# Reordering start-up DMAs on the sync queue, first-layer weights and edge-window store, and the edge-attribute split on GpSimd

A Trainium2 kernel in raw Bass, reviewed for correctness before it was run.

## The reference

~~~python
import numpy as np
import jax
import jax.numpy as jnp
def _softmax(x, axis=-1):
    return jax.nn.softmax(x, axis=axis)
def _gelu(x):
    return jax.nn.gelu(x, approximate=True)
def _silu(x):
    return jax.nn.silu(x)
def _sigmoid(x):
    return jax.nn.sigmoid(x)
def _layernorm(x, axis=-1, eps=1e-05):
    m = jnp.mean(x, axis=axis, keepdims=True)
    v = jnp.var(x, axis=axis, keepdims=True)
    return (x - m) / jnp.sqrt(v + eps)
def _scatter_add(tgt, idx, src, axis=0):
    return tgt.at[idx].add(src)
def _segment_sum(src, seg, n):
    return jax.ops.segment_sum(src, seg, n)
kernel_name = 'mk_gnn_preln_d4_gnn_r32_470e0b'
def setup_inputs(seed: int=0):
    np.random.seed(seed)
    _w = jnp.asarray
    def _rec_inputs():
        import jax
        import jax.numpy as jnp
        _gk = jax.random.key(seed)
        x = -0.000202 + 1 * jax.random.normal(jax.random.fold_in(_gk, 1), (3125, 128), jnp.float32)
        _s = jax.random.randint(jax.random.fold_in(_gk, 2), (25000,), 0, 3125, jnp.int32)
        _d = jax.random.randint(jax.random.fold_in(_gk, 3), (25000,), 0, 3125, jnp.int32)
        _loop = jnp.arange(3125, dtype=jnp.int32)
        src = jnp.concatenate([_s, _d, _loop])
        dst = jnp.concatenate([_d, _s, _loop])
        _o = jnp.argsort(dst, stable=True)
        src = src[_o]
        dst = dst[_o]
        edge_attr_2 = -0.000414295 + 0.999828 * jax.random.normal(jax.random.fold_in(_gk, 12), (53125, 2), jnp.float32)
        edge_weight = jax.random.uniform(jax.random.fold_in(_gk, 14), (53125,), jnp.float32, 0.0, 0.999998)
        return (x, src, dst, edge_attr_2, edge_weight)
    x, src, dst, edge_attr_2, edge_weight = _rec_inputs()
    def _L0_gnn_setup():
        import jax, jax.numpy as jnp
        import numpy as np
        N_NODES = 50000
        N_EDGES = 25000
        IN_DIM = 128
        OUT_DIM = 128
        EDGE_DIM = 2
        LN_EPS = 1e-05
        key = jax.random.key(seed)
        ks = jax.random.split(key, 8)
        s = lambda fan_in: 1.0 / np.sqrt(fan_in)
        x = jax.random.normal(ks[0], (N_NODES, IN_DIM), dtype=jnp.float32)
        edge_attr = jax.random.normal(ks[1], (N_EDGES, EDGE_DIM), dtype=jnp.float32)
        mW1 = jax.random.normal(ks[2], (2 * IN_DIM + EDGE_DIM, OUT_DIM), dtype=jnp.float32) * s(2 * IN_DIM + EDGE_DIM)
        mb1 = jnp.zeros((OUT_DIM,), jnp.float32)
        mW2 = jax.random.normal(ks[3], (OUT_DIM, OUT_DIM), dtype=jnp.float32) * s(OUT_DIM)
        mb2 = jnp.zeros((OUT_DIM,), jnp.float32)
        uW1 = jax.random.normal(ks[4], (IN_DIM + OUT_DIM, OUT_DIM), dtype=jnp.float32) * s(IN_DIM + OUT_DIM)
        ub1 = jnp.zeros((OUT_DIM,), jnp.float32)
        uW2 = jax.random.normal(ks[5], (OUT_DIM, OUT_DIM), dtype=jnp.float32) * s(OUT_DIM)
        ub2 = jnp.zeros((OUT_DIM,), jnp.float32)
        gamma = jnp.ones((OUT_DIM,), jnp.float32)
        beta = jnp.zeros((OUT_DIM,), jnp.float32)
        edge_index = jax.random.randint(ks[6], (2, N_EDGES), 0, N_NODES, dtype=jnp.int64 if jax.config.jax_enable_x64 else jnp.int32)
        return {'x': x, 'edge_attr': edge_attr, 'mW1': mW1, 'mb1': mb1, 'mW2': mW2, 'mb2': mb2, 'uW1': uW1, 'ub1': ub1, 'uW2': uW2, 'ub2': ub2, 'gamma': gamma, 'beta': beta, 'edge_index': edge_index}
    _L0_gnn_all = _L0_gnn_setup()
    _L0_gnn_in = {k: v for k, v in _L0_gnn_all.items() if k in ('mW1', 'mb1', 'mW2', 'mb2', 'uW1', 'ub1', 'uW2', 'ub2', 'gamma', 'beta')}
    del _L0_gnn_all
    def _L1_gnn_setup():
        import jax, jax.numpy as jnp
        import numpy as np
        N_NODES = 50000
        N_EDGES = 25000
        D_IN = 128
        D_OUT = 128
        key = jax.random.key(seed)
        k1, k2, k3, k4, k5 = jax.random.split(key, 5)
        shape_features = jax.random.normal(k1, (N_NODES, D_IN), dtype=jnp.float32)
        edge_src = jax.random.randint(k2, (N_EDGES,), 0, N_NODES, dtype=jnp.int64)
        edge_dst = jax.random.randint(k3, (N_EDGES,), 0, N_NODES, dtype=jnp.int64)
        limit = 0.1 * np.sqrt(6.0 / (D_IN + D_OUT))
        W1 = jax.random.uniform(k4, (D_IN, D_OUT), dtype=jnp.float32, minval=-limit, maxval=limit)
        W2 = jax.random.uniform(k5, (D_IN, D_OUT), dtype=jnp.float32, minval=-limit, maxval=limit)
        b1 = jnp.zeros((D_OUT,), dtype=jnp.float32)
        b2 = jnp.zeros((D_OUT,), dtype=jnp.float32)
        return {'shape_features': shape_features, 'edge_src': edge_src, 'edge_dst': edge_dst, 'W1': W1, 'b1': b1, 'W2': W2, 'b2': b2}
    _L1_gnn_all = _L1_gnn_setup()
    _L1_gnn_in = {k: v for k, v in _L1_gnn_all.items() if k in ('W1', 'b1', 'W2', 'b2')}
    del _L1_gnn_all
    def _L2_gnn_setup():
        import jax, jax.numpy as jnp
        import numpy as np
        N = 3125
        E = 18750
        D_IN = 128
        D_OUT = 128
        key = jax.random.key(seed)
        k1, k2, k3, k4 = jax.random.split(key, 4)
        x = jax.random.normal(k1, (N, D_IN), dtype=jnp.float32)
        edge_index = jax.random.randint(k2, (2, E), 0, N, dtype=jnp.int64)
        edge_weight = jax.random.uniform(k3, (E,), dtype=jnp.float32)
        W = jax.random.normal(k4, (D_IN, D_OUT), dtype=jnp.float32) / np.sqrt(D_IN)
        bias = jnp.zeros((D_OUT,), dtype=jnp.float32)
        return {'x': x, 'edge_index': edge_index, 'edge_weight': edge_weight, 'W': W, 'bias': bias}
    _L2_gnn_all = _L2_gnn_setup()
    _L2_gnn_in = {k: v for k, v in _L2_gnn_all.items() if k in ('W', 'bias')}
    del _L2_gnn_all
    def _L3_gnn_setup():
        import jax, jax.numpy as jnp
        import numpy as np
        N_NODES = 50000
        D_FEAT = 128
        N_EDGES = 18750
        ALPHA = 0.1
        def _appnp_k1(x, edge_index):
            n = x.shape[0]
            loops = jnp.arange(n, dtype=edge_index.dtype)
            src = jnp.concatenate([edge_index[0], loops])
            dst = jnp.concatenate([edge_index[1], loops])
            ones = jnp.ones(src.shape[0], dtype=x.dtype)
            deg = jax.ops.segment_sum(ones, dst, num_segments=n)
            dinv = jnp.where(deg > 0, jax.lax.rsqrt(deg), 0.0)
            norm = dinv[src] * dinv[dst]
            agg = jax.ops.segment_sum(x[src] * norm[:, None], dst, num_segments=n)
            return (1.0 - ALPHA) * agg + ALPHA * x
        key = jax.random.key(seed)
        k1, k2 = jax.random.split(key)
        x = jax.random.normal(k1, (N_NODES, D_FEAT), dtype=jnp.float32)
        edge_index = jax.random.randint(k2, (2, N_EDGES), 0, N_NODES, dtype=jnp.int64)
        return {'x': x, 'edge_index': edge_index}
    _L3_gnn_all = _L3_gnn_setup()
    _L3_gnn_in = {k: v for k, v in _L3_gnn_all.items() if k in ()}
    del _L3_gnn_all
    return {'x': x, 'src': src, 'dst': dst, 'edge_attr_2': edge_attr_2, 'edge_weight': edge_weight, 'L0_gnn_mW1': _L0_gnn_in['mW1'], 'L0_gnn_mb1': _L0_gnn_in['mb1'], 'L0_gnn_mW2': _L0_gnn_in['mW2'], 'L0_gnn_mb2': _L0_gnn_in['mb2'], 'L0_gnn_uW1': _L0_gnn_in['uW1'], 'L0_gnn_ub1': _L0_gnn_in['ub1'], 'L0_gnn_uW2': _L0_gnn_in['uW2'], 'L0_gnn_ub2': _L0_gnn_in['ub2'], 'L0_gnn_gamma': _L0_gnn_in['gamma'], 'L0_gnn_beta': _L0_gnn_in['beta'], 'L1_gnn_W1': _L1_gnn_in['W1'], 'L1_gnn_b1': _L1_gnn_in['b1'], 'L1_gnn_W2': _L1_gnn_in['W2'], 'L1_gnn_b2': _L1_gnn_in['b2'], 'L2_gnn_W': _L2_gnn_in['W'], 'L2_gnn_bias': _L2_gnn_in['bias']}
def reference(x, src, dst, edge_attr_2, edge_weight, L0_gnn_mW1, L0_gnn_mb1, L0_gnn_mW2, L0_gnn_mb2, L0_gnn_uW1, L0_gnn_ub1, L0_gnn_uW2, L0_gnn_ub2, L0_gnn_gamma, L0_gnn_beta, L1_gnn_W1, L1_gnn_b1, L1_gnn_W2, L1_gnn_b2, L2_gnn_W, L2_gnn_bias):
    import jax
    import jax.numpy as jnp
    def _L0_gnn_ref(x, edge_attr, mW1, mb1, mW2, mb2, uW1, ub1, uW2, ub2, gamma, beta, edge_index):
        import jax, jax.numpy as jnp
        import numpy as np
        N_NODES = 50000
        N_EDGES = 25000
        IN_DIM = 128
        OUT_DIM = 128
        EDGE_DIM = 2
        LN_EPS = 1e-05
        num_nodes = x.shape[0]
        src, dst = (edge_index[0], edge_index[1])
        msg_in = jnp.concatenate([x[src], x[dst], edge_attr], axis=-1)
        msgs = jnp.maximum(msg_in @ mW1 + mb1, 0.0) @ mW2 + mb2
        agg = jax.ops.segment_sum(msgs, dst, num_segments=num_nodes)
        cnt = jax.ops.segment_sum(jnp.ones((dst.shape[0],), x.dtype), dst, num_segments=num_nodes)
        agg = agg / jnp.clip(cnt, 1.0)[:, None]
        upd_in = jnp.concatenate([x, agg], axis=-1)
        upd = jnp.maximum(upd_in @ uW1 + ub1, 0.0) @ uW2 + ub2
        upd = upd + x
        mu = jnp.mean(upd, axis=-1, keepdims=True)
        var = jnp.mean(jnp.square(upd - mu), axis=-1, keepdims=True)
        return (upd - mu) * jax.lax.rsqrt(var + LN_EPS) * gamma + beta
    def _L1_gnn_ref(shape_features, edge_src, edge_dst, W1, b1, W2, b2):
        import jax, jax.numpy as jnp
        import numpy as np
        N_NODES = 50000
        N_EDGES = 25000
        D_IN = 128
        D_OUT = 128
        gathered = shape_features[edge_src]
        aggr = jax.ops.segment_sum(gathered, edge_dst, num_segments=shape_features.shape[0])
        out = shape_features @ W1 + b1 + (aggr @ W2 + b2)
        return out
    def _L2_gnn_ref(x, edge_index, edge_weight, W, bias):
        import jax, jax.numpy as jnp
        import numpy as np
        N = 3125
        E = 18750
        D_IN = 128
        D_OUT = 128
        n = x.shape[0]
        loop = jnp.arange(n, dtype=edge_index.dtype)
        row = jnp.concatenate([edge_index[0], loop])
        col = jnp.concatenate([edge_index[1], loop])
        ew = jnp.concatenate([edge_weight, jnp.ones((n,), dtype=x.dtype)])
        deg = jax.ops.segment_sum(ew, col, num_segments=n)
        dinv = jnp.where(deg > 0, jax.lax.rsqrt(deg), 0.0)
        norm = dinv[row] * ew * dinv[col]
        xw = x @ W
        msgs = norm[:, None] * xw[row]
        out = jax.ops.segment_sum(msgs, col, num_segments=n)
        return out + bias
    def _L3_gnn_ref(x, edge_index):
        import jax, jax.numpy as jnp
        import numpy as np
        N_NODES = 50000
        D_FEAT = 128
        N_EDGES = 18750
        ALPHA = 0.1
        def _appnp_k1(x, edge_index):
            n = x.shape[0]
            loops = jnp.arange(n, dtype=edge_index.dtype)
            src = jnp.concatenate([edge_index[0], loops])
            dst = jnp.concatenate([edge_index[1], loops])
            ones = jnp.ones(src.shape[0], dtype=x.dtype)
            deg = jax.ops.segment_sum(ones, dst, num_segments=n)
            dinv = jnp.where(deg > 0, jax.lax.rsqrt(deg), 0.0)
            norm = dinv[src] * dinv[dst]
            agg = jax.ops.segment_sum(x[src] * norm[:, None], dst, num_segments=n)
            return (1.0 - ALPHA) * agg + ALPHA * x
        h = _appnp_k1(x, edge_index)
        return x + jax.nn.relu(h)
    edge_index = jnp.stack([src, dst])
    h = jnp.maximum(_layernorm(x, axis=-1), 0.0)
    x = x + _L0_gnn_ref(h, edge_attr_2, L0_gnn_mW1, L0_gnn_mb1, L0_gnn_mW2, L0_gnn_mb2, L0_gnn_uW1, L0_gnn_ub1, L0_gnn_uW2, L0_gnn_ub2, L0_gnn_gamma, L0_gnn_beta, edge_index)
    h = jnp.maximum(_layernorm(x, axis=-1), 0.0)
    x = x + _L1_gnn_ref(h, src, dst, L1_gnn_W1, L1_gnn_b1, L1_gnn_W2, L1_gnn_b2)
    h = jnp.maximum(_layernorm(x, axis=-1), 0.0)
    x = x + _L2_gnn_ref(h, edge_index, edge_weight, L2_gnn_W, L2_gnn_bias)
    h = jnp.maximum(_layernorm(x, axis=-1), 0.0)
    x = x + _L3_gnn_ref(h, edge_index)
    return x
_drawn_inputs = setup_inputs
def setup_inputs(seed=0):
    import zlib
    import numpy as np
    out = dict(_drawn_inputs(seed))
    spreads = {'L0_gnn_mb1': (0.0, 0.425),
     'L0_gnn_mb2': (0.0, 0.1),
     'L0_gnn_ub1': (0.0, 0.1),
     'L0_gnn_ub2': (0.0, 0.1),
     'L0_gnn_gamma': (1.0, 0.2),
     'L0_gnn_beta': (0.0, 0.1),
     'L1_gnn_b1': (0.0, 0.1),
     'L1_gnn_b2': (0.0, 0.1),
     'L2_gnn_bias': (0.0, 0.1)}
    factors = {'edge_attr_2': 8.0}
    for name, (base, spread) in spreads.items():
        noise = np.random.default_rng([zlib.crc32(name.encode()), seed]).standard_normal(out[name].shape)
        drawn = base * np.exp(spread * noise) if base else spread * noise
        out[name] = jnp.asarray(drawn.astype(out[name].dtype))
    for name, factor in factors.items():
        out[name] = (out[name] * factor).astype(out[name].dtype)
    return out
~~~

## The kernel before

This version passed the check below.

Parts that the change does not touch are left out, as marked.

~~~python
import concourse.bass as bass
from concourse import mybir
from contextlib import ExitStack
def gnn_kernel(nc, x_in, src_in, dst_in, ea_in, ew_in, mW1, mb1, mW2, mb2, uW1, ub1, uW2, ub2,
               gamma, beta, W1, b1, W2, b2, W3, b3, out):
    fp32, bf16 = mybir.dt.float32, mybir.dt.bfloat16
    i32, u32, u8 = mybir.dt.int32, mybir.dt.uint32, mybir.dt.uint8
    fp32r = mybir.dt.float32r
    ALU = mybir.AluOpType
    ACT = mybir.ActivationFunctionType
    AX = mybir.AxisListType
    N, D = x_in.shape
    E = src_in.shape[0]
    EPS = 1e-5
    TINY = 2.0 ** -116
    NT = -(-N // 128)
    NP = NT * 128
    NR = N - (NT - 1) * 128
    NC = -(-NT // 4)
    TILES = [list(range(4 * j, min(4 * j + 4, NT))) for j in range(NC)]
    PARTS = 3
    QE = 512
    NQ = -(-E // QE)
    HALO = QE + 112
    QR = E - (NQ - 1) * QE
    QA = NQ // 16 * 16
    PAD_DST = 3135
    WIN = 125
    assert N <= PAD_DST < NP and NQ == 104 and QA == 96
    def first(q):
        return max(0, 30 * q + (q >> 3) - 47)
    assert first(NQ - 1) + 128 <= NP
    GROUPS = 7
    NBLK = GROUPS * 128
    STEPS = NP // 32
    CB = 8
    NW = CB // 2
    KCOLS = 4 * NT
    KBASE = -120
    ROWS16 = NQ * 32
    UC = 16
    assert KBASE + KCOLS < 0 and NBLK >= 8 * STEPS
    LAG = 4
    assert STEPS + LAG == NQ
    PIECES = [[t, t + 1] for t in range(0, NT - 3, 2)] + [list(range(NT - 3, NT))]
    NPC = len(PIECES)
    IN_SWEEP = NPC - 1
    PW = 256
    BEGIN = 57
    APART = 4
    def complete(t):
        return min(q for q in range(NQ) if q + 1 == NQ or first(q + 1) >= 128 * (t + 1))
    SLOT = {}
# ... lines 54 to 58 left out
    GT = 5
    NG = NT // GT
    GROUPS_1 = NG * NC
    assert NG * GT == NT
    P_tab = nc.dram_tensor("p_rows", [NP, D], fp32).ap()
    win_tab = nc.dram_tensor("edge_windows", [ROWS16, 256], i32).ap()
    dst_row = nc.dram_tensor("dst_row", [NQ, QE], bf16).ap()
    ea_rows = nc.dram_tensor("ea_rows", [2, NQ * QE], fp32).ap()
    cnt_tab = nc.dram_tensor("count_blocks", [STEPS, 128, 32 * NT], u8).ap()
    w_tab = nc.dram_tensor("weight_blocks", [STEPS, 128, 32 * NT], fp32).ap()
    deg_tab = nc.dram_tensor("degrees", [4, 4 * NBLK], fp32).ap()
    Q_tab = nc.dram_tensor("q_rows", [NP, D], fp32).ap()
    row_tabs = {s: nc.dram_tensor(f"rows_{s}", [NP, D], fp32).ap() for s in (2, 3, 4)}
    ctx = ExitStack()
    with ctx:
        def sb(name, shape, dt=fp32):
            return ctx.enter_context(nc.sbuf_tensor(name, shape, dt))
        def sem(name):
            return ctx.enter_context(nc.semaphore(name))
# ... lines 78 to 80 left out
        ST = sb("ST", [128, NP])
        with nc.sbuf_tensor("parts", [128, NT, 2, D], fp32r) as Hr:
# ... lines 83 to 116 left out
        ones = onesr[:, 0:1]
        w_m1 = sb("w_m1", [128, 2, D])
        w_m2 = sb("w_m2", [128, D])
        w_u1 = sb("w_u1", [128, 2, D])
# ... lines 121 to 129 left out
        with nc.sbuf_tensor("wide_a", [128, GT, 512], fp32r) as wide_a:
# ... lines 131 to 147 left out
        NWT = 17
        CON = 13
        RING = 3
        with nc.sbuf_tensor("wide_room", [128, RING * UC * 32 * NT // 2], fp32r) as wide_room:
# ... lines 152 to 158 left out
        GS, QS, TS, RS, OS, OUTS, SETS = 6, 6, 4, 3, 3, 4, 3
        LEAD = 4
# ... lines 161 to 164 left out
        G = carve(GS * 4 * D).rearrange("p (k c d) -> p k c d", k=GS, c=4)
# ... lines 166 to 174 left out
        R = g3_flat[:, 0:RS * 4 * D].rearrange("p (k c d) -> p k c d", k=RS, c=4)
# ... lines 176 to 182 left out
        CW = UC * 8 * NT
        room_c = [room[:, k * CW:k * CW + CW].bitcast(u8).rearrange("p (u h c) -> p u h c", u=UC, h=NT) for k in range(3)]
        F = 3
        count_bufs = room_c + [first_c]
        AT_C = {1: (F, 0, 1, 2, F, 2, F), 3: (F, 2, 1, 0, F, 2, 1)}
# ... lines 188 to 196 left out
        pw = early[0:NQ, QE:QE + 2 * HALO].rearrange("p (e f) -> p e f", f=2)
        pw_i = early[0:NQ, QE:QE + 2 * HALO].bitcast(i32)
        AT = QE + 2 * HALO
        ea_l = early[0:NQ, AT:AT + 2 * QE]
        ea_r = early[0:NQ, AT + 2 * QE:AT + 4 * QE].rearrange("p (i e) -> p i e", i=2)
        dst_b = early[0:NQ, AT + 4 * QE:AT + 4 * QE + QE // 2].bitcast(bf16)
        assert AT + 5 * QE <= 2 * NW * (KCOLS * (1 + PARTS) + 128) + 3 * 32 * NT
        Pst = G
        WE = GROUPS * 128
# ... lines 206 to 213 left out
        NCH = 4 * NQ
# ... lines 215 to 231 left out
        ps = ctx.enter_context(nc.psum_tensor("ps", [128, 8 * 512], fp32))
# ... lines 233 to 247 left out
        s_w = sem("weights_of_edges_loaded")
        s_ea = sem("ea_loaded")
        s_xc = [sem(f"x_loaded_{k}") for k in range(3)]
        s_wt = sem("weights_loaded")
        s_q125 = sem("window_tail_loaded")
        s_dve = sem("dve_chain")
# ... lines 254 to 258 left out
        s_lg = sem("last_dst_in_psum")
        s_pk = sem("edges_packed")
        s_pst = sem("edge_windows_stored")
        s_sidx = sem("windows_known")
        s_win = sem("windows_gathered")
        s_dr = sem("dst_in_window")
        s_drs = sem("dst_row_stored")
        s_eap = sem("ea_split")
        s_eas = sem("ea_rows_stored")
        s_srcf = sem("src_as_float")
# ... lines 269 to 285 left out
        LN = range(5)
# ... lines 287 to 290 left out
        STAGES = ["T0", "P", "Q", "A", "U", "V", "T1", "O1", "T2", "O2", "O3"]
        mm = {n: sem(f"{n}_done") for n in STAGES}
        ev = {n: sem(f"{n}_read") for n in STAGES}
        s_pt = sem("p_rows_stored")
        s_gat = [sem(f"gathered_{k}") for k in range(GS)]
        s_row = [sem(f"dst_spread_{k}") for k in range(TS // 2)]
# ... lines 297 to 366 left out
        ORDER = {1: [0, 1, 2, 3, 5, 6, 7, 4] + list(range(8, GROUPS_1)), 3: list(range(GROUPS_1))}
        place = {s: {m: n for n, m in enumerate(ORDER[s])} for s in ORDER}
        def widener(s, m):
            if m < (8 if s == 1 else 4) or m % NG == 2:
                return "POOL"
            return "DVE" if m % NG % 2 else "ACT"
        WIDE_SEM = {"POOL": s_con, "DVE": s_wd, "ACT": s_wa}
        def widened(s, m):
            by = widener(s, m)
            of = [(1, n) for n in ORDER[1] if widener(1, n) == by] + [(3, n) for n in ORDER[3] if widener(3, n) == by]
            at = of.index((s, m)) + 1
            return WIDE_SEM[by], (CON if by == "POOL" else 0) + at
        def all_multiplied(s, j):
            return max(place[s][NG * j + i] for i in range(NG)) + 1
        def widen(eng, s, m, copy):
            j, i, n = m // NG, m % NG, place[s][m]
            c = chunk_steps(j)[1]
            if s == 1 and j == 0:
                eng.wait_ge(s_lst, 16)
            else:
                eng.wait_ge(*landed(s, j, 0))
            if n >= 4:
                eng.wait_ge(s_den[s], n - 3)
            of = count_bufs[AT_C[s][j]][:, 0:c, GT * i:GT * i + GT, :].rearrange("p u h c -> p h u c")
            to = wide[n % 4][:, :, 0:32 * c].rearrange("p h (u c) -> p h u c", c=32)
            return copy(to, of)
        def chunk_steps(j):
            return UC * j, min(UC, STEPS - UC * j)
        LOADS = [(1, j, 0) for j in range(1, NC)]
        LOADS += [(2, j, half) for j in range(NC) for half in range(2)][:2 * NC - 1]
        LOADS += [(3, j, 0) for j in range(NC)]
        def landed(*load):
            n = LOADS.index(load)
            return s_ld[n % RING], 32 * (NPC // RING) + 16 * (n // RING + 1)
        NLOADS = 3 + 3 * (-(-(E // 128) // 64)) + 3
        def windows_of(a):
            return bass.AP(a.tensor, a.offset, [list(a.ap[0]), [32, 32], [1, 256]])
        def x_of(j):
            return (s_xc[0], 16) if j == 0 else (s_xc[1], 32) if j < 3 else (s_xc[2], 16 * (NC - 3))
        def load_degrees(eng, r):
            if r == 0:
                eng.wait_ge(s_dst4, 64)
            else:
                eng.dma_start(invb, deg_tab[2:3, 0:NP].to_broadcast([128, NP])).then_inc(s_dld, 16)
                eng.dma_start(aggT, deg_tab[3:4, 0:NP].to_broadcast([128, NP])).then_inc(s_dld, 16)
            for k in range(2):
                eng.dma_start(deg_r[:, k, :], deg_tab[k, 0:NP].rearrange("(t p) -> t p", p=128)).then_inc(s_dld, 16)
        def inv_of(g):
            at = PW * (g % 3) if g < IN_SWEEP else 0
            return inv_p[:, at:at + 128 * len(PIECES[g])]
        def cnt_of(g):
            at = PW * (g % 3) if g < IN_SWEEP else 0
            return cnt_p[:, at:at + 128 * len(PIECES[g])]
        @block.sync
        def _(sp):
            for j in range(NC - 1):
                sp.dma_start(x[:, 4 * j:4 * j + 4, :],
                             x_in[512 * j:512 * j + 512, :].rearrange("(t p) d -> p t d", p=128)).then_inc(x_of(j)[0], 16)
            sp.wait_ge(s_pad, 5)
            sp.dma_start(x[0:NR, NT - 1, :], x_in[128 * (NT - 1):N, :]).then_inc(x_of(NC - 1)[0], 16)
            for k in range(2):
                sp.dma_start(w_m1[:, k, :], mW1[k * D:k * D + D, :]).then_inc(s_wt, 16)
            for q0, q1 in ((1, QA + 1), (QA + 1, NQ)):
                sp.dma_start(prev_i[q0:q1, :], bass.AP(dst_in.tensor, q0 * QE - 2, [[QE, q1 - q0], [1, 2]]))\
                    .then_inc(s_prev, 16)
            flat = ea_in.rearrange("e i -> (e i)")
            sp.dma_start(ea_l[0:QA, :], flat[0:QA * 2 * QE].rearrange("(p e) -> p e", e=2 * QE)).then_inc(s_ea, 16)
            sp.wait_ge(s_pad, 7)
            sp.dma_start(ea_l[QA:NQ - 1, :],
                         flat[QA * 2 * QE:(NQ - 1) * 2 * QE].rearrange("(p e) -> p e", e=2 * QE)).then_inc(s_ea, 16)
            sp.dma_start(ea_l[NQ - 1:NQ, 0:2 * QR],
                         flat[(NQ - 1) * 2 * QE:2 * E].rearrange("(a e) -> a e", a=1)).then_inc(s_ea, 16)
            sp.wait_ge(s_pk, 2)
            for q0, q1 in ((0, QA), (QA, NQ)):
                sp.dma_start(win_tab[32 * q0:32 * q1, :].rearrange("(q j) c -> q j c", j=32), windows_of(pw_i[q0:q1, :]))\
                    .then_inc(s_pst, 16)
            sp.dma_start(mb2r[:, :], mb2.rearrange("(a p) -> a p", a=1)).then_inc(s_q125, 16)
            for k in range(QS):
                sp.dma_start(Qr[WIN + 1:128, k, :], mW1[2 * D:2 * D + 2, :]).then_inc(s_q125, 16)
                sp.dma_start(Qr[WIN:WIN + 1, k, :], mb1.rearrange("(a d) -> a d", a=1)).then_inc(s_q125, 16)
            sp.wait_ge(s_dr, 2)
            sp.dma_start(dst_row, dst_b).then_inc(s_drs, 16)
            sp.wait_ge(s_eap, 1)
            sp.dma_start(ea_rows.rearrange("i (q e) -> q i e", e=QE), ea_r).then_inc(s_eas, 16)
            def rows_of_two(q):
                k = q // 2 % (TS // 2)
                sp.dma_start(row_bc[:, 2 * k:2 * k + 2, :],
                             bass.AP(dst_row.tensor, q * QE, [[0, 128], [QE, 2], [1, QE]])).then_inc(s_row[k], 16)
                sp.dma_start(sT[WIN + 1:128, 2 * k:2 * k + 2, :],
                             ea_rows[:, q * QE:(q + 2) * QE].rearrange("i (k e) -> i k e", k=2)).then_inc(s_ear[k], 16)
            def piece_degrees(g):
                n, k = 128 * len(PIECES[g]), g % 3
                at = cols_at(PIECES[g])
                if g >= 3:
                    sp.wait_ge(ev["A"], g - 2 if g < IN_SWEEP else IN_SWEEP)
                sp.dma_start(inv_of(g), deg_tab[2:3, at].to_broadcast([128, n])).then_inc(s_ld[k], 16)
                sp.dma_start(cnt_of(g), deg_tab[0:1, at]).then_inc(s_ld[k], 16)
            sp.wait_ge(s_drs, 16)
            sp.wait_ge(s_eas, 16)
            for q in range(0, TS, 2):
                rows_of_two(q)
            loads = [(w_m2[:, :], mW2), (w_u1[:, 0, :], uW1[0:D, :]), (w_u1[:, 1, :], uW1[D:2 * D, :]),
                     (w_u2[:, :], uW2), (w_11[:, :], W1), (w_12[:, :], W2), (w_3[:, :], W3),
                     (cols[:, 0:1], mb2.rearrange("(p a) -> p a", a=1)),
                     (cols[:, 1:2], ub1.rearrange("(p a) -> p a", a=1))]
            for slot, v in ((B_U2, ub2), (B_GA, gamma), (B_BE, beta), (B_L1, b1), (B_L1B, b2), (B_L2, b3)):
                loads.append((bc[:, slot, :], v.rearrange("(a d) -> a d", a=1).to_broadcast([128, D])))
            assert len(loads) == NWT - 2
            for q in range(NQ):
                if 0 <= q - 8 < len(loads):
                    to, of = loads[q - 8]
                    sp.dma_start(to, of).then_inc(s_wt, 16)
                if q % 2 == 1 and q + TS < NQ:
                    sp.wait_ge(s_pre, q + 1)
                    sp.wait_ge(s_sT, q + 1)
                    rows_of_two(q - 1 + TS)
                if q == 49:
                    sp.wait_ge(s_deg, 4)
                    for k in range(4):
                        sp.dma_start(deg_tab[k, :].rearrange("(g p w) -> p g w", g=GROUPS, w=4), degw[:, k, :, :])\
                            .then_inc(s_dst4, 16)
                if q == 30:
                    for k in range(OUTS // 2):
                        sp.wait_ge(s_cst[k], 16 * (UC // OUTS))
                    sp.dma_start(first_c[:, :, :, :].rearrange("p u h c -> p u (h c)"),
                                 cnt_tab[0:UC, :, :].rearrange("u p c -> p u c")).then_inc(s_lst, 16)
                if q == 52:
                    load_degrees(sp, 0)
                    for g in range(3):
                        piece_degrees(g)
                if q > BEGIN and (q - BEGIN) % APART == 2 and 3 <= (q - BEGIN) // APART + 3 < IN_SWEEP:
                    piece_degrees((q - BEGIN) // APART + 3)
                if q == BEGIN + APART * IN_SWEEP - 1:
                    piece_degrees(IN_SWEEP)
                u = q - LAG
                if u >= 0 and u % 2 == 1:
                    k = u // 2 % (OUTS // 2)
                    sp.wait_ge(s_cev, 2 * (u + 1))
                    sp.dma_start(cnt_tab[u - 1:u + 1, :, :].rearrange("u p c -> p u c"),
                                 cnt_out[:, 2 * k:2 * k + 2, :, :].rearrange("p u h c -> p u (h c)")).then_inc(s_cst[k], 16)
                    sp.wait_ge(s_wev, 2 * (u + 1))
                    sp.dma_start(w_tab[u - 1:u + 1, :, :].rearrange("u p c -> p u c"),
                                 w_out[:, 2 * k:2 * k + 2, :, :].rearrange("p u h c -> p u (h c)")).then_inc(s_wst[k], 16)
            def wait_widened(s, j):
                for i in range(NG):
                    sp.wait_ge(*widened(s, NG * j + i))
            def load_counts(s, j):
                u0, c = chunk_steps(j)
                sp.dma_start(count_bufs[AT_C[s][j]][:, 0:c, :, :].rearrange("p u h c -> p u (h c)"),
                             cnt_tab[u0:u0 + c, :, :].rearrange("u p c -> p u c")).then_inc(landed(s, j, 0)[0], 16)
            def load_weights(j, half):
                u0 = UC * j + UC // 2 * half
                c = min(UC // 2, STEPS - u0)
                n = 2 * j + half
                if n == 0:
                    wait_widened(1, 1)
                    wait_widened(1, 2)
# ... lines 524 to 571 left out
            with sp.Else():
# ... lines 573 to 576 left out
                for i in range(2):
                    sp.dma_start(z_wc[:, i, :], mW1[2 * D + i:2 * D + i + 1, :].to_broadcast([128, D])).then_inc(z_ld, 16)
                sp.dma_start(z_mb, mb1.rearrange("(a d) -> a d", a=1).to_broadcast([128, D])).then_inc(z_ld, 16)
                whole_c = E // 128
# ... lines 581 to 587 left out
                        .then_inc(z_ld, 16)
                some = E - 128 * whole_c
                for to, of in ((z_dsti, dst_in), (z_w, ew_in)):
                    sp.dma_start(to[0:some, whole_c:whole_c + 1], of[128 * whole_c:E].rearrange("(p c) -> p c", c=1))\
                        .then_inc(z_ld, 16)
                sp.dma_start(z_ea[0:some, whole_c, :], ea_in[128 * whole_c:E, :]).then_inc(z_ld, 16)
                for j in range(NC):
                    c = 4 if j < NC - 1 else NT - 4 * (NC - 1)
                    sp.wait_ge(ev["Q"], j + 1)
                    sp.dma_start(Q_tab[512 * j:512 * j + 128 * c, :].rearrange("(t p) d -> p t d", p=128),
                                 z_st[:, j % 2, 0:128 * c].rearrange("p (t d) -> p t d", d=D)).then_inc(z_qst, 16)
                sp.wait_ge(z_deg, 2)
                sp.dma_start(deg_tab[0:1, 0:NP], ST[0:1, :]).then_inc(s_dst4, 16)
                sp.dma_start(deg_tab[1:2, 0:NP], ST[1:2, :]).then_inc(s_dst4, 16)
                sp.dma_start(deg_tab[2:3, 0:NP], invb[0:1, :]).then_inc(s_dst4, 16)
                sp.dma_start(deg_tab[3:4, 0:NP], aggT[0:1, :]).then_inc(s_dst4, 16)
                sp.wait_ge(s_dst4, 128)
                load_degrees(sp, 1)
                for s, tile, ready in ((2, h, s_rows[2]), (3, h, s_rows[3]), (4, g3, s_rows[4])):
                    sp.wait_ge(ready, seen(s, 1, NC - 1))
                    sp.dma_start(row_tabs[s].rearrange("(t p) d -> p t d", p=128), tile[:, :, :])\
                        .then_inc(z_kst, 16)
                store_out(1)
        @block.gpsimd
        def _(pool):
            links = [0]
            def link(ins):
                links[0] += 1
                ins.then_inc(s_pool, 1)
                pool.wait_ge(s_pool, links[0])
            def count_up(to, pattern, base=0, step=0):
                return pool.iota(to, pattern=pattern, base=base, channel_multiplier=step,
                                 allow_small_or_imprecise_dtypes=True)
            count_up(pio[:, :], [[0, 1]], step=1).then_inc(s_con, 1)
            count_up(pio_i[:, :], [[0, 1]], step=1).then_inc(s_con, 1)
            pool.memset(eps[:, :], EPS).then_inc(s_con, 1)
            link(pool.memset(ident[:, :], 0.0))
            pool.affine_select(out=ident[:, :], in_=ident[:, :], compare_op=ALU.not_equal, fill=1.0, base=0,
                               pattern=[[-1, 128]], channel_multiplier=1).then_inc(s_con, 1)
            count_up(thr[:, :], [[512, GROUPS]], step=4).then_inc(s_con, 1)
            count_up(iota[:, :], [[1, 128]]).then_inc(s_con, 1)
            pool.memset(onesr[:, :], 1.0).then_inc(s_con, 1)
            pool.memset(whole[:, :], 0.0).then_inc(s_con, 1)
            def normed_rows(j):
                pool.wait_ge(s_norm[0], j + 1)
                for t in TILES[j]:
                    last = pool.tensor_scalar(h[:, t, :], x[:, t, :], rs[:, t:t + 1], nb[:, t:t + 1], ALU.mult, ALU.add)
                last.then_inc(s_rows[0], 1)
            count_up(T_c, [[4, NBLK]]).then_inc(s_con, 1)
            for j in range(2):
                normed_rows(j)
            pool.wait_ge(s_w, 48)
            pool.tensor_copy(pw[:, :, 1], w_l).then_inc(s_pk, 1)
            for j in range(2, NC):
                normed_rows(j)
            count_up(npio[:, :], [[0, 1]], step=-1).then_inc(s_con, 1)
            count_up(iota_k[:, :, :], [[1, KCOLS], [0, 2]], base=KBASE).then_inc(s_con, 1)
            count_up(iota_l[:, :, :], [[1, 128], [0, 2]]).then_inc(s_con, 1)
            pool.memset(zerob[:, :], 0.0).then_inc(s_con, 1)
            pool.wait_ge(s_ea, 48)
            pool.tensor_copy(ea_r, ea_l.rearrange("p (e i) -> p i e", i=2)).then_inc(s_eap, 1)
            def rows_at(to, table, at):
                return pool.indirect_dma_start(to, None, table, bass.IndirectOffsetOnAxis(ap=at, axis=0))
            pool.wait_ge(s_edE, 1)
            pool.wait_ge(s_pt, 16 * NC)
            for q in range(NQ):
                if q >= GS:
                    pool.wait_ge(s_pre, q - GS + 1)
                for c in range(4):
                    rows_at(G[:, q % GS, c, :], P_tab, idx[:, q, c:c + 1]).then_inc(s_gat[q % GS], 16)
                if q == 2:
                    pool.wait_ge(s_pst, 32)
                    pool.wait_ge(s_sidx, 1)
                    for g in range(GROUPS):
                        rows_at(win_i[:, g, :, :].rearrange("p e f -> p (e f)"), win_tab, sidx[:, g:g + 1])\
                            .then_inc(s_win, 16)
            def widen_group(s, m):
                widen(pool, s, m, pool.tensor_copy).then_inc(s_con, 1)
            def lo_part(j):
                pool.wait_ge(s_hi, NPC + j + 1)
                pool.tensor_tensor(tiles_of(Hr[:, :, 1, :], j), tiles_of(g3, j), tiles_of(hi_read, j), ALU.subtract)\
                    .then_inc(s_lo, 1)
            pool.wait_ge(s_oh, NQ)
            pool.wait_ge(s_bop, STEPS)
            widen_group(1, 0)
            pool.wait_ge(s_pre, NQ)
            widen_group(1, 1)
            widen_group(1, 2)
            for k in range(OUTS // 2):
                pool.wait_ge(s_cst[k], stored_blocks())
            for m in (3, 5, 6, 7, 4):
                widen_group(1, m)
            for m in range(8, GROUPS_1):
                if widener(1, m) == "POOL":
                    widen_group(1, m)
            for j in range(4):
                lo_part(j)
            pool.wait_ge(s_den[1], GROUPS_1)
            widen_group(3, 0)
            pool.wait_ge(s_den[2], 2 * NC - 3)
            widen_group(3, 1)
            pool.wait_ge(s_den[2], 2 * NC - 2)
            widen_group(3, 2)
            widen_group(3, 3)
            lo_part(4)
            for m in range(4, GROUPS_1):
                if widener(3, m) == "POOL":
                    widen_group(3, m)
            pool.wait_ge(s_flag, 1)
            flag = pool.value_load(flag_i[0:1, 0:1], min_val=0, max_val=1)
            with pool.If(flag > 0):
                pool.sem_inc(z_set, 1)
            with pool.Else():
                pool.wait_ge(s_out, 16 * NC)
                count_up(z_iota, [[1, NP]]).then_inc(z_set, 1)
                pool.wait_ge(z_ld, 16 * NLOADS)
                flat_idx = idx[:, :, :].rearrange("p q c -> p (q c)")
                for s in (1, 2, 3, 4):
                    if s == 1:
                        pool.wait_ge(z_qst, 16 * NC)
                        pool.wait_ge(s_pt, 32 * NC)
                    else:
                        pool.wait_ge(z_kst, 16 * (s - 1))
# ... lines 711 to 720 left out
        def _(act):
# ... lines 722 to 729 left out
            for tile, array, arrived in edges_in:
                act.dma_start(tile[0:QA, 0:HALO], bass.AP(array.tensor, 0, [[QE, QA], [1, HALO]])).then_inc(arrived, 16)
            for n, (tile, array, arrived) in enumerate(edges_in):
                act.wait_ge(s_pad, n + 1)
                act.dma_start(tile[QA:NQ - 1, 0:HALO], bass.AP(array.tensor, QA * QE, [[QE, NQ - 1 - QA], [1, HALO]]))\
                    .then_inc(arrived, 16)
                act.dma_start(tile[NQ - 1:NQ, 0:QR],
# ... lines 737 to 759 left out
            def store_P_again(j):
                act.wait_ge(s_pt, 16 * (NC + j))
                to = rest[:, j % 2, 0:width(j)]
                act.wait_ge(mm["P"], NC + j + 1)
                act.activation(to, bank(6 + j % 2, width(j)), ACT.Copy).then_inc(ev["P"], 1)
                act.wait_ge(ev["P"], NC + j + 1)
                act.dma_start(P_tab[512 * j:512 * j + width(j), :].rearrange("(t p) d -> p t d", p=128),
                              to.rearrange("p (t d) -> p t d", d=D)).then_inc(s_pt, 16)
            root(0, 0)(0)
            root(0, 0)(1)
            def store_P(j):
                act.wait_ge(ev["P"], j + 1)
                act.dma_start(P_tab[512 * j:512 * j + width(j), :].rearrange("(t p) d -> p t d", p=128),
                              P_row(j)[:, 0:width(j)].rearrange("p (t d) -> p t d", d=D)).then_inc(s_pt, 16)
            for j in range(NC):
                read_T0(0)(j)
# ... lines 776 to 974 left out
        def _(dve):
            links = [0]
            def link(ins):
                links[0] += 1
                ins.then_inc(s_dve, 1)
                dve.wait_ge(s_dve, links[0])
            dve.memset(src_l[QA:NQ, :], 0).then_inc(s_pad, 1)
            dve.memset(dst_l[QA:NQ, :], PAD_DST).then_inc(s_pad, 1)
            dve.memset(w_l[QA:NQ, :], 0.0).then_inc(s_pad, 1)
            dve.memset(prev_i[0:1, :], -1).then_inc(s_pad, 1)
            dve.memset(x[:, NT - 1, :], 0.0).then_inc(s_pad, 1)
# ... lines 986 to 1010 left out
            dve.memset(sT[96:128, :, :], 1.0).then_inc(s_pad, 1)
            dve.memset(ea_l[QA:NQ, :], 0.0).then_inc(s_pad, 1)
            dve.wait_ge(s_con, 2)
            link(dve.tensor_single_scalar(q8_i[:, :], pio_i[:, :], 3, ALU.arith_shift_right))
# ... lines 1015 to 1026 left out
            dve.wait_ge(s_srcf, 1)
            dve.scalar_tensor_tensor(pw_i.rearrange("p (e f) -> p e f", f=2)[:, :, 0], dst_f, 4096.0, src_f,
                                     ALU.mult, ALU.add).then_inc(s_pk, 1)
            norm(0, 0)(1)
            for j in range(2, NC):
# ... lines 1032 to 1055 left out
            dve.tensor_tensor(whole[0:NQ, 1:2], span[0:NQ, 2:3], span[0:NQ, 3:4], ALU.add)
            dve.wait_ge(s_pk, 2)
            dve.memset(ST[:, :], 0.0).then_inc(s_zero, 1)
            def windows_begin():
# ... lines 1060 to 1155 left out
            def bias_h0(r):
                dve.wait_ge(s_wt, 16 * NWT)
                dve.wait_ge(mm["T0"], (r + 1) * NC)
                dve.scalar_tensor_tensor(h[:, :, :], h[:, :, :], 0.0, bias_of(B_U2, NT), ALU.max, ALU.add).then_inc(s_x0, 1)
# ... lines 1160 to 1395 left out
                    dve.tensor_scalar(z_R, z_R, 0.0, None, ALU.max).then_inc(z_rdy, 1)
                bias_h0(1)
                bias_x(B_BE)
                layer0(1)
                with dve.Fori(0, NCH) as c:
                    onehot_all(2, c)
                    dve.wait_ge(z_gat[2], c * 16 + 16)
                    dve.tensor_copy(z_R, z_G[:, 0, :]).then_inc(z_rdy, 1)
                layer1(1)
                with dve.Fori(0, NCH) as c:
                    onehot_all(3, c)
                    dve.wait_ge(z_gat[3], c * 16 + 16)
                    dve.tensor_scalar(z_R, z_G[:, 0, :], z_w[:, bass.ds(c, 1)], None, ALU.mult).then_inc(z_rdy, 1)
                layer2(1)
                with dve.Fori(0, NCH) as c:
                    onehot_all(4, c)
                    dve.wait_ge(z_gat[4], c * 16 + 16)
                    dve.tensor_copy(z_R, z_G[:, 0, :]).then_inc(z_rdy, 1)
                layer3(1)
        @block.tensor
        def _(pe):
            def transposes(to, source, tiles):
                for n, t in enumerate(tiles):
                    last = pe.transpose(ps[:, to + 128 * n:to + 128 * n + 128], source[:, t, :], ident[:, :])
                return last
            def last_dst():
                pe.wait_ge(s_of, 1)
                for g in range(GROUPS):
                    last = pe.matmul(bank(0)[:, 33 * g:33 * g + 33], T_b[0:NQ, 128 * g:128 * g + 128], last16[0:NQ, :],
                                     start=True, stop=True)
                last.then_inc(s_lg, 1)
            def edges(n, array, ready):
                pe.wait_ge(ready, 1)
                for c in range(4):
                    last = pe.transpose(ps[:, 512 * n + NQ * c:512 * n + NQ * (c + 1)],
                                        array[:, 128 * c:128 * c + 128], ident[0:NQ, 0:NQ])
                last.then_inc(s_edT, 1)
            def make_T0(r):
                def stage(j):
                    pe.wait_ge(s_rows[0], r * NC + j + 1)
                    if j >= 2:
                        pe.wait_ge(ev["T0"], r * NC + j - 1)
                    transposes(512 * (4 + j % 2), h, TILES[j]).then_inc(mm["T0"], 1)
                return stage
            def node_rows(stage_name, r, weights):
                def stage(j):
                    pe.wait_ge(ev["T0"], r * NC + j + 1)
                    if j >= 2:
                        pe.wait_ge(ev[stage_name], r * NC + j - 1)
                    for k, t in enumerate(TILES[j]):
                        last = pe.matmul(bank(6 + j % 2)[:, 128 * k:128 * k + 128], hT[:, 128 * t:128 * t + 128],
                                         weights, start=True, stop=True)
                    last.then_inc(mm[stage_name], 1)
                return stage
            pe.wait_ge(s_con, 4)
            pe.wait_ge(s_wt, 32)
            make_P = node_rows("P", 0, w_m1[:, 0, :])
            for j in range(NC):
                make_T0(0)(j)
                if j:
                    make_P(j - 1)
                if j == NC - 2:
                    edges(2, src_f, s_srcf)
                    edges(1, dst_r, s_dr)
            make_P(NC - 1)
            last_dst()
            def q_window(n):
                at = first(n)
                pe.matmul(q_bank(n), hT[:, at:at + 128], w_m1[:, 1, :], start=True, stop=True).then_inc(s_Qmm, 1)
            def pre(n):
                if n == 0:
                    pe.wait_ge(s_q125, 32 * QS + 16)
                pe.wait_ge(s_gat[n % GS], 64 * (n // GS + 1))
                pe.wait_ge(s_ear[n // 2 % (TS // 2)], 16 * (n // TS + 1))
                pe.wait_ge(s_sT, n + 1)
                pe.wait_ge(s_Qr, n + 1)
                if n >= 2:
                    pe.wait_ge(s_R, n - 1)
                for c in range(4):
                    to = bank(n % 2)[:, 128 * c:128 * c + 128]
                    pe.matmul(to, ident[:, :], G[:, n % GS, c, :], start=True, stop=False)
                    last = pe.matmul(to, sT[:, n % TS, 128 * c:128 * c + 128], Qr[:, n % QS, :], start=False, stop=True)
                last.then_inc(s_pre, 1)
            def seg(n):
                pe.wait_ge(s_R, n + 1)
                pe.wait_ge(s_oh, n + 1)
                if n >= 2:
                    pe.wait_ge(s_add, n - 1)
                pe.wait_ge(s_Qr, min(max(n - 1, 0) + LEAD, NQ))
                if n - 2 in SLOT:
                    name, g = SLOT[n - 2]
                    pe.wait_ge(ev[name], g + 1)
                for c in range(4):
                    last = pe.matmul(bank(2 + n % 2, 128), R[:, n % RS, c, :], oh[:, n % OS, c, :],
                                     start=c == 0, stop=c == 3)
                last.then_inc(s_seg, 1)
            def blocks(u, hh):
                if hh == 0:
                    pe.wait_ge(s_bop, u + 1)
                    if u == 0:
                        pe.wait_ge(s_kev, 3)
                        pe.wait_ge(s_flag, 1)
                if u >= 1:
                    pe.wait_ge(s_cev, 2 * u + hh - 1)
                    pe.wait_ge(s_wev, 2 * u + hh - 1)
                k = u % SETS
                for b in range(NW):
                    i, t = (NW * hh + b) // 2, b % 2
                    lo, to = sta[:, k, i, :, t], block_out(hh)[:, b, 0:2 * KCOLS]
                    pe.matmul(to.rearrange("p (a c) -> p a c", a=2), lo, mov[:, k, 0:2, i, :, t], start=True, stop=False)
                    for a in range(1, PARTS):
                        weighed = pe.matmul(to[:, KCOLS:2 * KCOLS], lo, mov[:, k, 1 + a, i, :, t],
                                            start=False, stop=a == PARTS - 1)
                weighed.then_inc(s_wmm, 1)
            def keys(n, of, b):
# ... lines 1511 to 1537 left out
            for q in range(NQ):
# ... lines 1539 to 1551 left out
                if q == 40:
                    pe.wait_ge(s_wt, 16 * NWT)
                u = q - LAG
                if u >= 0:
# ... lines 1556 to 1693 left out
            with pe.Else():
                pe.wait_ge(s_out, 16 * NC)
                pipeline((0, make_T0(1)), (1, node_rows("P", 1, w_m1[:, 0, :])))
                def make_Q(j):
                    pe.wait_ge(ev["P"], 2 * NC)
                    node_rows("Q", 0, w_m1[:, 1, :])(j)
                pipeline((0, make_Q))
                pe.sem_inc(z_mm, 1)
# ... lines 1702 to 1727 left out
_INS = ['x', 'src', 'dst', 'edge_attr_2', 'edge_weight', 'L0_gnn_mW1', 'L0_gnn_mb1', 'L0_gnn_mW2', 'L0_gnn_mb2',
        'L0_gnn_uW1', 'L0_gnn_ub1', 'L0_gnn_uW2', 'L0_gnn_ub2', 'L0_gnn_gamma', 'L0_gnn_beta', 'L1_gnn_W1',
        'L1_gnn_b1', 'L1_gnn_W2', 'L1_gnn_b2', 'L2_gnn_W', 'L2_gnn_bias']
_OUT = (3125, 128)
def kernel(**inputs):
# ... lines 1733 to 1738 left out
    for name in _INS:
        a = _np.ascontiguousarray(inputs[name])
        arrays[f"in_{name}"] = a
        args.append(nc.dram_tensor(f"in_{name}", a.shape, _mybir.dt.from_np(a.dtype), kind="ExternalInput").ap())
    args.append(nc.dram_tensor("out_0", _OUT, _mybir.dt.float32, kind="ExternalOutput").ap())
# ... lines 1744 to 1747 left out
~~~

## The change

The change shortens the start of the kernel. The two halves of `w_m1` are loaded between the `x` chunks, so the first P matmuls do not wait behind every node row, and TensorE waits for them only after the transposes of two chunks. The edge-attribute split on GpSimd moves ahead of four constant fills. The large `win_tab` store moves behind the small loads and the first `rows_of_two`, and is held until nearly all P rows are stored, so that its traffic does not delay the P stores that the gathers need.

~~~diff
--- before.py
+++ after.py
@@ -421,12 +421,12 @@
         def _(sp):
             for j in range(NC - 1):
                 sp.dma_start(x[:, 4 * j:4 * j + 4, :],
                              x_in[512 * j:512 * j + 512, :].rearrange("(t p) d -> p t d", p=128)).then_inc(x_of(j)[0], 16)
+                if j in (1, 2):
+                    sp.dma_start(w_m1[:, j - 1, :], mW1[(j - 1) * D:j * D, :]).then_inc(s_wt, 16)
             sp.wait_ge(s_pad, 5)
             sp.dma_start(x[0:NR, NT - 1, :], x_in[128 * (NT - 1):N, :]).then_inc(x_of(NC - 1)[0], 16)
-            for k in range(2):
-                sp.dma_start(w_m1[:, k, :], mW1[k * D:k * D + D, :]).then_inc(s_wt, 16)
             for q0, q1 in ((1, QA + 1), (QA + 1, NQ)):
                 sp.dma_start(prev_i[q0:q1, :], bass.AP(dst_in.tensor, q0 * QE - 2, [[QE, q1 - q0], [1, 2]]))\
                     .then_inc(s_prev, 16)
             flat = ea_in.rearrange("e i -> (e i)")
@@ -435,12 +435,8 @@
             sp.dma_start(ea_l[QA:NQ - 1, :],
                          flat[QA * 2 * QE:(NQ - 1) * 2 * QE].rearrange("(p e) -> p e", e=2 * QE)).then_inc(s_ea, 16)
             sp.dma_start(ea_l[NQ - 1:NQ, 0:2 * QR],
                          flat[(NQ - 1) * 2 * QE:2 * E].rearrange("(a e) -> a e", a=1)).then_inc(s_ea, 16)
-            sp.wait_ge(s_pk, 2)
-            for q0, q1 in ((0, QA), (QA, NQ)):
-                sp.dma_start(win_tab[32 * q0:32 * q1, :].rearrange("(q j) c -> q j c", j=32), windows_of(pw_i[q0:q1, :]))\
-                    .then_inc(s_pst, 16)
             sp.dma_start(mb2r[:, :], mb2.rearrange("(a p) -> a p", a=1)).then_inc(s_q125, 16)
             for k in range(QS):
                 sp.dma_start(Qr[WIN + 1:128, k, :], mW1[2 * D:2 * D + 2, :]).then_inc(s_q125, 16)
                 sp.dma_start(Qr[WIN:WIN + 1, k, :], mb1.rearrange("(a d) -> a d", a=1)).then_inc(s_q125, 16)
@@ -464,8 +460,13 @@
             sp.wait_ge(s_drs, 16)
             sp.wait_ge(s_eas, 16)
             for q in range(0, TS, 2):
                 rows_of_two(q)
+            sp.wait_ge(s_pk, 2)
+            sp.wait_ge(s_pt, 16 * (NC - 1))
+            for q0, q1 in ((0, QA), (QA, NQ)):
+                sp.dma_start(win_tab[32 * q0:32 * q1, :].rearrange("(q j) c -> q j c", j=32), windows_of(pw_i[q0:q1, :]))\
+                    .then_inc(s_pst, 16)
             loads = [(w_m2[:, :], mW2), (w_u1[:, 0, :], uW1[0:D, :]), (w_u1[:, 1, :], uW1[D:2 * D, :]),
                      (w_u2[:, :], uW2), (w_11[:, :], W1), (w_12[:, :], W2), (w_3[:, :], W3),
                      (cols[:, 0:1], mb2.rearrange("(p a) -> p a", a=1)),
                      (cols[:, 1:2], ub1.rearrange("(p a) -> p a", a=1))]
@@ -639,14 +640,14 @@
             pool.wait_ge(s_w, 48)
             pool.tensor_copy(pw[:, :, 1], w_l).then_inc(s_pk, 1)
             for j in range(2, NC):
                 normed_rows(j)
+            pool.wait_ge(s_ea, 48)
+            pool.tensor_copy(ea_r, ea_l.rearrange("p (e i) -> p i e", i=2)).then_inc(s_eap, 1)
             count_up(npio[:, :], [[0, 1]], step=-1).then_inc(s_con, 1)
             count_up(iota_k[:, :, :], [[1, KCOLS], [0, 2]], base=KBASE).then_inc(s_con, 1)
             count_up(iota_l[:, :, :], [[1, 128], [0, 2]]).then_inc(s_con, 1)
             pool.memset(zerob[:, :], 0.0).then_inc(s_con, 1)
-            pool.wait_ge(s_ea, 48)
-            pool.tensor_copy(ea_r, ea_l.rearrange("p (e i) -> p i e", i=2)).then_inc(s_eap, 1)
             def rows_at(to, table, at):
                 return pool.indirect_dma_start(to, None, table, bass.IndirectOffsetOnAxis(ap=at, axis=0))
             pool.wait_ge(s_edE, 1)
             pool.wait_ge(s_pt, 16 * NC)
@@ -1447,12 +1448,13 @@
                                          weights, start=True, stop=True)
                     last.then_inc(mm[stage_name], 1)
                 return stage
             pe.wait_ge(s_con, 4)
-            pe.wait_ge(s_wt, 32)
             make_P = node_rows("P", 0, w_m1[:, 0, :])
             for j in range(NC):
                 make_T0(0)(j)
+                if j == 1:
+                    pe.wait_ge(s_wt, 32)
                 if j:
                     make_P(j - 1)
                 if j == NC - 2:
                     edges(2, src_f, s_srcf)
~~~

## The check

The check is the build for the chip, then a run in the instruction-level simulator with its race detector on. The run must end, and the outputs must be finite and agree with the reference within bounds. The ways it can end:

A. it passes
B. a data race: two accesses to the same memory (SBUF, PSUM or DRAM) that nothing orders, a PSUM bank conflict among them
C. a semaphore race: a wait that different increments can meet, or an increment or clear that is not ordered with a wait and can change what the wait sees
D. deadlock or hang: instructions wait on each other for ever, whether the build finds the cycle, the simulator stops, or the run times out
E. NaN or inf turns up in an output or on the way
F. wrong values: finite, but they differ from the reference by more than the check allows
G. a read of memory that was never written or still holds another tile's data, or an access out of bounds
H. the build refuses the kernel: no space, an operand or instruction that the hardware rules do not allow, or a check of the builder such as low-precision accumulation
I. the chip stops the program with an error

## The review, before the run

Sizes: N = 3125, so NT = 25 and NC = 7. P is stored in seven DMAs, the last only 128 rows.

**Least trusted: `sp.wait_ge(s_pt, 16 * (NC - 1))`.** `s_pt` is raised by `store_P(j)` on the ACT queue, 16 per store, reaching 112 in the first pass. The new wait asks for 96 of 112. The visible body of `store_P` waits only for `ev["P"] >= j + 1`, then issues, and never waits for an earlier store. Stores 5 and 6 can therefore be in flight together.

Count it: five complete stores give 80. Eleven engine increments from store 5 and five from store 6 also make 96. So the wait does not name stores 0 to 5; different sets of increments meet it. The Trainium skill, "DMA: Bandwidth & Descriptors", says that completion is not FIFO per issuing engine and warns against a threshold shared by two DMAs in flight.

The data after the wait does not depend on P, because the window store reads `pw_i`, which `s_pk >= 2` covers. Wrong values are thus not the concern. A detector that examines semaphores can still object to the wait itself.

The rest of the kernel avoids this pattern:
- `x_of` splits seven loads over three semaphores and always waits for a semaphore's full total: 16, 32 and `16 * (NC - 3)`.
- `store_P_again` waits `s_pt >= 16 * (NC + j)` before each new store, although its buffer has two slots.
- Pool waits for the full `16 * NC`.
- The partial wait on `s_cst[k]` at `q == 30` appears safe if evacuation waits for the old store before reusing a `cnt_out` slot, which would serialise stores on each semaphore.

What could save the new wait is hidden code that orders store 6 after stores 0 to 5. G has six 512-column slots (`GS = 6`), so the seventh chunk might reuse one behind a wait for 96. It may equally lie in `rest`, with no such wait.

**Deadlock.** SP now blocks on P stores 0 to 5. These need `x`, `w_m1`, the transposes and `edges(...)`. The `x`, `w_m1`, `prev_i` and `ea_l` loads are issued earlier on SP, and the edge arrays come from ACT. The only DMAs held back are the window stores, plus everything after them. The visible consumer of `s_pst` is Pool at `q == 2`, already behind `s_pt >= 16 * NC`. No visible cycle.

**`w_m1`.** `j in (1, 2)` yields slices 0 and 1 with the right rows of `mW1`; two increments give 32. PE waits for 32 before `make_P(0)`, the first reader. Later `s_wt` loads start at `q = 8`, behind `s_pre`, hence after PE's wait. Safe.

**`ea_r`.** The copy still follows `s_ea >= 48`, and `sp.wait_ge(s_eap, 1)` still precedes the store. The constant fills keep their order and still bring `s_con` to 13. Safe.

**`Qr` and `mb2r` loads.** They lose the ordering that `s_pk >= 2` gave before. They still follow `s_pad >= 7`. A race needs aliasing with early scratch on those partitions; none is visible, though the carving is hidden.

**`pw` in `early`.** It is now read later. Window gathering waits `s_pst >= 32`, so work depending on `s_win` stays behind it. A compute overlay that relied on the earlier issue with no wait at all would already have raced.

**`row_bc` and `sT`.** The first `rows_of_two` still follow `s_drs`, `s_eas` and the `sT` memset. Safe.

**Shapes, dtypes, PSUM and numerics.** Unchanged. `T0` uses banks 4 and 5, P uses 6 and 7, and the `ev` waits are the same.

Chances: A 32%, B 6%, C 54%, D 5%, E 0.5%, F 1%, G 0.5%, H 0.5%, I 0.5%.

Forecast: C.

## The result

The version failed with a semaphore race.

~~~text
SemaphoreRace: SP (I-93) waits for semaphore $186 p_rows_stored >= 96, which can be met by Activation (I-2471) (incremented it to 16), Activation (I-2479) (incremented it to 32), Activation (I-2487) (incremented it to 48), Activation (I-2493) (incremented it to 64), Activation (I-2501) (incremented it to 80), Activation (I-2505) (incremented it to 96) and also by Activation (I-2479) (incremented it to 32), Activation (I-2487) (incremented it to 48), Activation (I-2493) (incremented it to 64), Activation (I-2501) (incremented it to 80), Activation (I-2505) (incremented it to 96), Activation (I-2509) (incremented it to 112): on hardware the wait may pass after either.
~~~

## The repair

A later version passed the same check. Against the failing version:

~~~diff
--- before.py
+++ after.py
@@ -456,19 +456,19 @@
                 if g >= 3:
                     sp.wait_ge(ev["A"], g - 2 if g < IN_SWEEP else IN_SWEEP)
                 sp.dma_start(inv_of(g), deg_tab[2:3, at].to_broadcast([128, n])).then_inc(s_ld[k], 16)
                 sp.dma_start(cnt_of(g), deg_tab[0:1, at]).then_inc(s_ld[k], 16)
             sp.wait_ge(s_drs, 16)
             sp.wait_ge(s_eas, 16)
             for q in range(0, TS, 2):
                 rows_of_two(q)
             sp.wait_ge(s_pk, 2)
-            sp.wait_ge(s_pt, 16 * (NC - 1))
+            sp.wait_ge(s_pt, 16 * NC)
             for q0, q1 in ((0, QA), (QA, NQ)):
                 sp.dma_start(win_tab[32 * q0:32 * q1, :].rearrange("(q j) c -> q j c", j=32), windows_of(pw_i[q0:q1, :]))\
                     .then_inc(s_pst, 16)
             loads = [(w_m2[:, :], mW2), (w_u1[:, 0, :], uW1[0:D, :]), (w_u1[:, 1, :], uW1[D:2 * D, :]),
                      (w_u2[:, :], uW2), (w_11[:, :], W1), (w_12[:, :], W2), (w_3[:, :], W3),
                      (cols[:, 0:1], mb2.rearrange("(p a) -> p a", a=1)),
                      (cols[:, 1:2], ub1.rearrange("(p a) -> p a", a=1))]
             for slot, v in ((B_U2, ub2), (B_GA, gamma), (B_BE, beta), (B_L1, b1), (B_L1B, b2), (B_L2, b3)):
                 loads.append((bc[:, slot, :], v.rearrange("(a d) -> a d", a=1).to_broadcast([128, D])))
~~~

## Why

The fault is one line added on the SP queue, before the moved window stores:

`sp.wait_ge(s_pt, 16 * (NC - 1))`

With N = 3125, NT is 25 and NC is 7, so the wait asks for 96. `s_pt` is raised by `store_P(j)` on the Activation queue, whose DMA ends in `.then_inc(s_pt, 16)`. There is one store for each of the seven chunks, so the first pass brings the semaphore to 112. The threshold is one store short of that total.

What precedes each store is `act.wait_ge(ev["P"], j + 1)`. It orders the issue of store j behind the evacuation of its PSUM bank. It says nothing about whether earlier stores have completed. The stores are issued in order, but they may complete in another order.

The tool's message shows this. It lists seven Activation instructions, which raise the semaphore to 16, 32 and so on up to 112. Counted in that order they are the stores j = 0 to 6. The first set it gives for 96 is I-2471 to I-2505, stores 0 to 5. The second set drops I-2471 and adds I-2509, which is stores 1 to 6. Both sets add up to 6 × 16 = 96. The wait can therefore pass while the first store is still in flight, and nothing ties the value 96 to any particular six stores. The body of `store_P` is printed whole; its callers, which are left out, could have held such an order. The message shows that none orders store 6 behind the completion of store 0.

The repair changes that one line to `sp.wait_ge(s_pt, 16 * NC)`. At 112 every store of the first pass must have completed, so only one set of increments can meet the wait. The later increments cannot take part: `store_P_again(j)` starts with `act.wait_ge(s_pt, 16 * (NC + j))`, which is already 112 for j = 0. GpSimd had used the same threshold, `pool.wait_ge(s_pt, 16 * NC)`, in the version that passed at first.

This cures the race and does not merely silence the check: the wait now names a definite set of events. In return, the window stores are also held until the last P store, of one 128-row tile, has completed.

The repair touches nothing else. The early `w_m1` loads, the later `pe.wait_ge(s_wt, 32)`, the earlier `ea_r` copy, and the `mb2r` and `Qr` loads that no longer follow `s_pk` all stay in the version that passed. None of them caused the failure.

The evidence does not settle whether the change makes the kernel faster, because no timing is given. A separate semaphore for the last store would let SP wait for exactly the first six; that is not run.

## On a chip

In the code shown, a chip would probably take no harm: the stores behind the wait read `pw_i`, which `s_pk >= 2` covers, and GpSimd gathers from `P_tab` only after its own wait for 112, so an early pass would change only timing. Left-out code that relies on this SP wait is not excluded. The Trainium skill, "DMA: Bandwidth & Descriptors", reports stale data on trn2 from such thresholds where the data behind the wait does depend on the DMA.

## The review in hindsight

The review was right. The step that decided it was to set the threshold against the total, "The new wait asks for 96 of 112", and then to see that `store_P` waits only for `ev["P"]` and never for an earlier store. Comparing the wait with `x_of` and with the existing `16 * NC` wait showed that the kernel waits for full totals on the `x` loads and, on GpSimd, on the first-pass P stores.

It also separated the fault from wrong values, by noting that the window store reads `pw_i` and not P.

Its example was narrower than the run. It took stores 0 to 4 as complete and mixed increments of stores 5 and 6, while the tool exchanges store 0 for store 6 as whole DMAs. The missing completion order that it named covers both. The order through a reused slot that it held open does not exist for this pair, as the message shows.

## What to carry to other kernels

When a wait is added on a semaphore that several DMAs raise, add up all increments that can have been made by the time it passes, those of DMAs still in flight included, and compare the sum with the threshold. A threshold below that sum names no particular DMAs unless every DMA left out of the count is issued only after all the counted ones have completed; issuing them in order from one queue does not give that. Wait for the full total, or give the DMA that must be left out its own semaphore and change every other wait that counted it. This holds also for a wait meant only to pace traffic: the checker refused this one although no data dependency on it is visible.
